# A change to a kernel

A Trainium2 kernel in Tile for eight cores. Each change is traced through the code before it is run; then its result is given, and at the end why.

## The inputs

From the reference program:

~~~python
kernel_name = 'mk_adj_ffn_d1_adj_r2_b4e8ac'
~~~

The reference program's inputs, by name, type and shape, before any split over the cores:

~~~text
x: bfloat16 [128, 64, 128]
adj: bfloat16 [128, 64, 64]
L0_gnn_W_rel: bfloat16 [128, 128]
L0_gnn_b_rel: bfloat16 [128]
L0_gnn_W_root: bfloat16 [128, 128]
L0_gnn_ln_gamma: bfloat16 [128]
L0_gnn_ln_beta: bfloat16 [128]
L0_ffn_Wg: bfloat16 [8, 128]
L0_ffn_bg: bfloat16 [8]
L0_ffn_W1: bfloat16 [8, 512, 128]
L0_ffn_b1: bfloat16 [8, 512]
L0_ffn_W2: bfloat16 [8, 128, 512]
L0_ffn_b2: bfloat16 [8, 128]
~~~

## The kernel

This version passes the check below.

~~~python
from contextlib import ExitStack
from concourse import bass, mybir
from concourse.masks import make_identity
FP32 = mybir.dt.float32
BF16 = mybir.dt.bfloat16
ALU = mybir.AluOpType
ACTF = mybir.ActivationFunctionType
AX = mybir.AxisListType
P = 128
NT = 8
G = 4
TPG = 2
GT = TPG * P
E = 8
HC = 4
EPS = 1e-5
def input_shard_spec():
    ax = ("core_a", "core_b", "hbm")
    return {
        "x": (ax, None, None),
        "adj": (ax, None, None),
        "L0_ffn_W1": (ax, None, None),
        "L0_ffn_W2": (ax, None, None),
        "L0_ffn_b1": (ax, None),
    }
def kernel(tc, ins, outs):
    nc = tc.nc
    with ExitStack() as ctx:
        ctx.enter_context(tc.manual_schedule())
        const = ctx.enter_context(tc.sbuf_pool(name="const", bufs=1))
        work = ctx.enter_context(tc.sbuf_pool(name="work", bufs=2))
        small = ctx.enter_context(tc.sbuf_pool(name="small", bufs=2))
        hpool = ctx.enter_context(tc.sbuf_pool(name="hpool", bufs=9))
        ps_up = ctx.enter_context(tc.psum_pool(name="ps_up", bufs=4))
        ps_acc = ctx.enter_context(tc.psum_pool(name="ps_acc", bufs=2))
        ps_m = ctx.enter_context(tc.psum_pool(name="ps_m", bufs=2))
        dram = ctx.enter_context(tc.tile_pool(name="dram", bufs=1, space=bass.MemoryType.DRAM))
        x_sb = const.tile([P, NT, P], BF16, name="x_sb")
        gb = const.tile([P, 2], BF16, name="gb")
        wcat = const.tile([P, 2, P], BF16, name="wcat")
        adj_sb = const.tile([P, NT, P], BF16, name="adj_sb")
        w1n = const.tile([P, HC, P], BF16, name="w1n")
        w2n = const.tile([P, P, HC], BF16, name="w2n")
        pad = const.tile([P, 4, P], BF16, name="pad")
        wg_sb = const.tile([E, P + 1], BF16, name="wg_sb")
        eps_t = const.tile([P, 2], FP32, name="eps_t")
        gbf = const.tile([P, 2], FP32, name="gbf")
        wgp = const.tile([P, 2, P], BF16, name="wgp")
        wgd = const.tile([E, P], FP32, name="wgd")
        wgT = const.tile([P, 2, E], BF16, name="wgT")
        ident = const.tile([P, P], BF16, name="ident")
        adjT = const.tile([P, NT, P], BF16, name="adjT")
        b1n = const.tile([P, HC], BF16, name="b1n")
        w1p = const.tile([P, HC, P], BF16, name="w1p")
        w1s = const.tile([P, HC * P], BF16, name="w1s")
        w2s = const.tile([P, HC * P], BF16, name="w2s")
        wT1 = const.tile([P, E, HC * P], BF16, name="wT1")
        wT2 = const.tile([P, E, HC * P], BF16, name="wT2")
        zt_bufs = [const.tile([P, 2 + 2 * (k == 2), P], BF16, name=f"zb{k}") for k in range(3)]
        cc_bufs = [const.tile([P, 2 + 2 * (k == 2), P], BF16, name=f"cb{k}") for k in range(3)]
        xv = ins["x"][:, :, :].flatten().rearrange("(t p d) -> p t d", p=P, d=P)
        av = ins["adj"][:, :, :].rearrange("(t b) i j -> b i t j", b=2)
        mine = const.tile([P, NT, P], BF16, name="mine")
        every = [const.tile([P, 8, 2 if g < 3 else 1, P], BF16, name=f"every{g}") for g in range(G + 1)]
        cc = ctx.enter_context(tc.collective(replica_groups=[list(range(8))],
                                             shared_outs=[ev[:] for ev in every] + [wT1[:], wT2[:]], sems=G + 3))
        zero = const.tile([P, 4, P], BF16, name="zero")
        nc.sync.dma_start(out=x_sb[:, 0:2, :], in_=xv[:, 0:2, :])
        nc.scalar.dma_start(out=w1n[:], in_=ins["L0_ffn_W1"][0].rearrange("(p c) d -> p c d", c=HC))
        make_identity(nc, ident[:])
        nc.gpsimd.dma_start(out=gb[:, 0:1], in_=ins["L0_gnn_ln_gamma"][:].unsqueeze(1))
        nc.gpsimd.dma_start(out=gb[:, 1:2], in_=ins["L0_gnn_ln_beta"][:].unsqueeze(1))
        nc.gpsimd.dma_start(out=wg_sb[:, 0:P], in_=ins["L0_ffn_Wg"][:, :])
        nc.gpsimd.dma_start(out=wg_sb[:, P:P + 1], in_=ins["L0_ffn_bg"][:].unsqueeze(1))
        nc.vector.memset(zero[:], 0.0)
        nc.vector.memset(pad[:], 0.0)
        nc.vector.memset(adj_sb[:], 0.0)
        nc.vector.memset(pad[0:1, 0, :], 1.0)
        nc.vector.memset(eps_t[:, 0:1], EPS)
        nc.vector.memset(eps_t[:, 1:2], EPS * EPS)
        nc.vector.memset(wgp[:], 0.0)
        for k in range(2):
            nc.vector.memset(zt_bufs[k][:], 1.0)
            nc.vector.memset(cc_bufs[k][:], 0.0)
        nc.scalar.dma_start(out=x_sb[:, 2:4, :], in_=xv[:, 2:4, :])
        nc.scalar.preload_act_table_set("natural_log_exp_and_others")
        nc.sync.dma_start(out=b1n[:], in_=ins["L0_ffn_b1"][0].rearrange("(p c) -> p c", c=HC))
        nc.sync.dma_start(out=w2n[:], in_=ins["L0_ffn_W2"][0].rearrange("d (p c) -> d p c", c=HC))
        nc.sync.dma_start(out=adj_sb[0:64, :, 0:64], in_=av[0])
        nc.sync.dma_start(out=adj_sb[64:128, :, 64:128], in_=av[1])
        nc.sync.dma_start(out=wcat[:, 0, :], in_=ins["L0_gnn_W_rel"][:, :])
        nc.sync.dma_start(out=wcat[:, 1, :], in_=ins["L0_gnn_W_root"][:, :])
        nc.sync.dma_start(out=pad[0:1, 1, :], in_=ins["L0_gnn_b_rel"][:].unsqueeze(0))
        nc.sync.dma_start(out=x_sb[:, 4:NT, :], in_=xv[:, 4:NT, :])
        nc.sync.dma_start(out=pad[0:E, 2, :], in_=ins["L0_ffn_b2"][:, :])
        nc.gpsimd.tensor_copy(gbf[:], gb[:])
        nc.gpsimd.tensor_tensor(out=w1p[:, :, 0:P - 1], in0=w1n[:, :, 0:P - 1],
                                in1=w1n[:, :, P - 1:P].to_broadcast([P, HC, P - 1]), op=ALU.subtract)
        nc.gpsimd.tensor_copy(w1p[:, :, P - 1:P], b1n[:].unsqueeze(2))
        def warm(n):
            w = ps_up.tile([P, 4, P], FP32, name="pup")
            for _ in range(n):
                nc.tensor.matmul(w[:], lhsT=zero[:, 0, :], rhs=zero[:], start=True, stop=True)
        warm(7)
        def prep_gate_a():
            nc.vector.tensor_scalar(out=wgd[:], in0=wg_sb[:, 0:P], scalar1=wg_sb[:, P - 1:P], scalar2=None,
                                    op0=ALU.subtract)
            nc.vector.tensor_copy(wgd[:, P - 1:P], wg_sb[:, P:P + 1])
            nc.vector.tensor_copy(wgp[0:E, 0, :], wgd[:])
            nc.vector.tensor_tensor(out=wgp[0:E, 1, :], in0=wgd[:], in1=wgp[0:E, 0, :], op=ALU.subtract)
        def prep_gate_b():
            pwg = ps_up.tile([P, 2, P], BF16, name="pup")
            nc.tensor.transpose(pwg[:, 0, :], wgp[:, 0, :], ident[:])
            nc.tensor.transpose(pwg[:, 1, :], wgp[:, 1, :], ident[:])
            nc.vector.tensor_copy(wgT[:], pwg[:, :, 0:E])
        def prep_adj(t0, n, eng):
            pa = ps_up.tile([P, n, P], BF16, name="pup")
            for k in range(n):
                nc.tensor.transpose(pa[:, k, :], adj_sb[:, t0 + k, :], ident[:])
            if eng:
                nc.scalar.copy(adjT[:, t0:t0 + n, :], pa[:])
            else:
                nc.vector.tensor_copy(adjT[:, t0:t0 + n, :], pa[:])
        load = {"a": 0.0, "v": 0.0}
        def ld(a=0.0, v=0.0):
            load["a"] += a
            load["v"] += v
        def evac_copy(dst, src, eng=None):
            if eng is None:
                eng = "a" if load["a"] + 0.48 <= load["v"] + 0.35 else "v"
            if eng == "a":
                ld(a=0.48)
                nc.scalar.copy(dst, src)
            else:
                ld(v=0.35)
                nc.vector.tensor_copy(dst, src)
        def prep_w2(eng):
            pw = ps_up.tile([P, HC, P], BF16, name="pup")
            for c in range(HC):
                nc.tensor.transpose(pw[:, c, :], w2n[:, :, c], ident[:])
            evac_copy(w2s[:], pw[:].rearrange("p c q -> p (c q)"), eng)
        def prep_w1(eng):
            pw = ps_up.tile([P, HC, P], BF16, name="pup")
            for c in range(HC):
                nc.tensor.transpose(pw[:, c, :], w1p[:, c, :], ident[:])
            evac_copy(w1s[:], pw[:].rearrange("p c q -> p (c q)"), eng)
        def ln_stats(src, n, tag):
            st = small.tile([P, n, 6], FP32, name="st" + tag)
            mv = small.tile([P, n, 2], FP32, name="mv" + tag)
            for t in range(n):
                nc.vector.bn_stats(out=st[:, t, :], in_=src[:, t, :])
            for t in range(n):
                nc.vector.bn_aggr(out=mv[:, t, :], in_=st[:, t, :])
            return mv
        def front(k, t0, n, res):
            sfx = str(n)
            psA, nmA = (ps_acc, "acc") if k == 1 else (ps_m, "pm")
            psB, nmB = (ps_up, "pup") if k == 1 else (ps_m, "pm")
            early = nc.vector if k == 0 else nc.gpsimd
            xg = x_sb[:, t0:t0 + n, :]
            mv = ln_stats(xg, n, "a" + sfx)
            ld(v=0.28 * n)
            yield
            if k == 2:
                yield
            ld(a=0.7)
            lnv = small.tile([P, 2, n], FP32, name="lnv" + sfx)
            rr = small.tile([P, 2, n], FP32, name="rr" + sfx)
            nc.scalar.activation(lnv[:, 1, :], mv[:, :, 1], ACTF.Ln, bias=eps_t[:, 1:2], scale=1.0 + EPS)
            nc.scalar.activation(rr[:, 1, :], lnv[:, 1, :], ACTF.Exp, scale=-0.5)
            nc.scalar.activation(lnv[:, 0, :], mv[:, :, 1], ACTF.Ln, bias=eps_t[:, 0:1], scale=1.0)
            nc.scalar.activation(rr[:, 0, :], lnv[:, 0, :], ACTF.Exp, scale=-0.5)
            yield
            hn = work.tile([P, n, P], BF16, name="hn" + sfx)
            for t in range(n):
                nc.vector.tensor_scalar(out=hn[:, t, :], in0=xg[:, t, :], scalar1=mv[:, t, 0:1],
                                        scalar2=rr[:, 1, t:t + 1], op0=ALU.subtract, op1=ALU.mult)
            if k == 2:
                ld(v=0.9)
                yield
            yield
            pt = psA.tile([P, n, P], BF16, name=nmA)
            for t in range(n):
                nc.tensor.transpose(pt[:, t, :], hn[:, t, :], ident[:])
            yield
            ld(a=0.2 + 0.11 * n)
            hT = work.tile([P, n, P], BF16, name="hT" + sfx)
            if k == 0:
                nc.vector.tensor_scalar(out=hT[:], in0=pt[:], scalar1=gbf[:, 0:1], scalar2=gbf[:, 1:2], op0=ALU.mult, op1=ALU.add)
            else:
                nc.scalar.activation(hT[:], pt[:], ACTF.Identity, bias=gbf[:, 1:2], scale=gbf[:, 0:1])
            yield
            ab = small.tile([P, 3, n], FP32, name="ab" + sfx)
            early.tensor_scalar(out=ab[:, 0, :], in0=rr[:, 0, :], scalar1=1.0, scalar2=1.0, op0=ALU.mult, op1=ALU.add)
            if k == 0:
                nc.vector.scalar_tensor_tensor(out=ab[:, 2, :], in0=rr[:, 0, :], scalar=-1.0, in1=mv[:, :, 0], op0=ALU.mult, op1=ALU.mult)
            else:
                nc.gpsimd.tensor_tensor(out=ab[:, 1, :], in0=rr[:, 0, :], in1=mv[:, :, 0], op=ALU.mult)
                nc.gpsimd.tensor_scalar(out=ab[:, 2, :], in0=ab[:, 1, :], scalar1=-1.0, scalar2=0.0, op0=ALU.mult, op1=ALU.add)
            s = work.tile([P, n, P], FP32, name="s" + sfx)
            for t in range(n):
                early.tensor_scalar(out=s[:, t, :], in0=xg[:, t, :], scalar1=ab[:, 0, t:t + 1],
                                    scalar2=ab[:, 2, t:t + 1], op0=ALU.mult, op1=ALU.add)
            yield
            pu = psA.tile([P, n, P], FP32, name=nmA)
            for t in range(n):
                nc.tensor.matmul(pu[:, t, :], lhsT=hT[:, t, :], rhs=wcat[:, 0, :], start=(t == 0), stop=(t == n - 1))
            pc = psA.tile([P, n, P], FP32, name=nmA)
            for t in range(n):
                nc.tensor.matmul(pc[:, t, :], lhsT=hT[:, t, :], rhs=wcat[:, 1, :], start=(t == 0), stop=False)
            for t in range(n):
                nc.tensor.matmul(pc[:, t, :], lhsT=pad[:, 0, :], rhs=pad[:, 1, :], start=False, stop=False)
            yield
            ld(a=0.05 + 0.11 * n)
            u = work.tile([P, n, P], BF16, name="u" + sfx)
            nc.scalar.copy(u[:], pu[:])
            yield
            for t in range(n):
                nc.tensor.matmul(pc[:, t, :], lhsT=adjT[:, t0 + t, :], rhs=u[:, t, :], start=False, stop=(t == n - 1))
            yield
            y = work.tile([P, n, P], FP32, name="y" + sfx, bufs=2)
            nc.vector.scalar_tensor_tensor(out=y[:], in0=pc[:], scalar=0.0, in1=s[:], op0=ALU.max, op1=ALU.add)
            mv2 = ln_stats(y, n, "b" + sfx)
            ld(v=0.43 * n)
            yield
            if k == 2:
                yield
            ld(a=0.3)
            ln2 = small.tile([P, n], FP32, name="ln2" + sfx)
            nc.scalar.activation(ln2[:], mv2[:, :, 1], ACTF.Ln, bias=eps_t[:, 0:1], scale=1.0)
            r2 = small.tile([P, n], FP32, name="r2" + sfx)
            nc.scalar.activation(r2[:], ln2[:], ACTF.Exp, scale=-0.5)
            yield
            z = zt_bufs[k]
            for t in range(n):
                nc.vector.tensor_scalar(out=z[:, t, 0:P - 1], in0=y[:, t, 0:P - 1], scalar1=mv2[:, t, 0:1],
                                        scalar2=r2[:, t:t + 1], op0=ALU.subtract, op1=ALU.mult)
            ld(v=0.26 * n)
            if k == 2:
                yield
            yield
            pz = psB.tile([P, n, P], BF16, name=nmB)
            for t in range(n):
                nc.tensor.transpose(pz[:, t, :], z[:, t, :], ident[:])
            yield
            ld(a=0.05 + 0.11 * n)
            zT = work.tile([P, n * P], BF16, name="zT" + sfx)
            nc.scalar.copy(zT[:], pz[:].rearrange("p t q -> p (t q)"))
            for j in range(n // 2):
                res[j]["zT"] = zT[:, j * GT:(j + 1) * GT]
                res[j]["y"] = y[:, 2 * j:2 * j + 2, :]
            yield
            pg = psB.tile([P, n, E], FP32, name=nmB)
            for t in range(n):
                for j in range(2):
                    nc.tensor.matmul(pg[:, t, :], lhsT=zT[:, t * P:(t + 1) * P], rhs=wgT[:, j, :],
                                     start=(t == 0 and j == 0), stop=(t == n - 1 and j == 1))
            yield
            ld(v=0.35)
            mx = small.tile([P, n, 8], FP32, name="mx" + sfx)
            for t in range(n):
                nc.vector.max(out=mx[:, t, :], in_=pg[:, t, :])
            dd = small.tile([P, n, E], FP32, name="dd" + sfx)
            nc.vector.tensor_tensor(out=dd[:], in0=pg[:], in1=mx[:, :, 0:1].to_broadcast([P, n, E]), op=ALU.subtract)
            mk = small.tile([P, n, E], FP32, name="mk" + sfx)
            nc.vector.tensor_tensor(out=mk[:], in0=pg[:], in1=mx[:, :, 1:2].to_broadcast([P, n, E]), op=ALU.is_ge)
            yield
            ex = small.tile([P, n, E], FP32, name="ex" + sfx)
            nc.scalar.activation(ex[:], dd[:], ACTF.Exp)
            yield
            ld(v=0.4)
            em = small.tile([P, n, E], FP32, name="em" + sfx)
            nc.vector.tensor_tensor(out=em[:], in0=ex[:], in1=mk[:], op=ALU.mult)
            sm = small.tile([P, n], FP32, name="sm" + sfx)
            nc.vector.reduce_sum(out=sm[:], in_=em[:], axis=AX.X)
            rs = small.tile([P, n], FP32, name="rs" + sfx)
            nc.vector.reciprocal(rs[:], sm[:])
            c = cc_bufs[k]
            if k == 0:
                c32 = small.tile([P, n, E], FP32, name="c32" + sfx)
                nc.vector.tensor_tensor(out=c32[:], in0=em[:], in1=rs[:].unsqueeze(2).to_broadcast([P, n, E]), op=ALU.mult)
                nc.vector.tensor_copy(c[:, :, 0:E], c32[:])
                res[0]["c"] = c32
            else:
                nc.vector.tensor_tensor(out=c[:, :, 0:E], in0=em[:], in1=rs[:].unsqueeze(2).to_broadcast([P, n, E]), op=ALU.mult)
            yield
            pct = ps_up.tile([P, n, P], BF16, name="pup")
            for t in range(n):
                nc.tensor.transpose(pct[:, t, :], c[:, t, :], ident[:])
            yield
            ld(v=0.2)
            cT = work.tile([P, n * P], BF16, name="cT" + sfx)
            nc.vector.tensor_copy(cT[:], pct[:].rearrange("p t q -> p (t q)"))
            for j in range(n // 2):
                res[j]["cT"] = cT[:, j * GT:(j + 1) * GT]
            yield
            if k > 0:
                cd = dram.tile([E, n * P], BF16, name=f"cd{k}")
                nc.sync.dma_start(out=cd[:], in_=cT[0:E, :])
                for j in range(n // 2):
                    cbc = work.tile([P, E, GT], BF16, name="cbc", bufs=3)
                    for q in range(2):
                        nc.sync.dma_start(out=cbc[:, 4 * q:4 * q + 4, :],
                                          in_=cd[4 * q:4 * q + 4, j * GT:(j + 1) * GT].partition_broadcast(P))
                    res[j]["cbc"] = cbc
                yield
        def scale_z(g, k):
            r = res[g]
            load["v"] += 0.34
            if k == 0:
                r["zc"] = work.tile([P, E, GT], BF16, name="zc")
            nc.vector.tensor_tensor(out=r["zc"][:, 2 * k:2 * k + 2, :], in0=r["zT"].unsqueeze(1).to_broadcast([P, 2, GT]),
                                    in1=r["cbc"][:, 2 * k:2 * k + 2, :], op=ALU.mult)
        def relu_evac(dst, src):
            if load["a"] + 0.48 <= load["v"] + 0.6:
                ld(a=0.48)
                nc.scalar.activation(dst, src, ACTF.Relu)
            else:
                ld(v=0.6)
                nc.vector.tensor_scalar(out=dst, in0=src, scalar1=0.0, scalar2=None, op0=ALU.max)
        def up(e, rhs):
            h = hpool.tile([P, HC, GT], BF16, name="h")
            for j in range(2):
                pu = ps_up.tile([P, 2, GT], FP32, name="pup")
                for c in range(2):
                    nc.tensor.matmul(pu[:, c, :], lhsT=wT1[:, e, (2 * j + c) * P:(2 * j + c + 1) * P], rhs=rhs, start=(c == 0), stop=(c == 1))
                relu_evac(h[:, 2 * j:2 * j + 2, :], pu[:])
            return h
        def up1(e, rhs):
            h = hpool.tile([P, HC, P], BF16, name="h1")
            pu = ps_up.tile([P, HC, P], FP32, name="pup")
            for c in range(HC):
                nc.tensor.matmul(pu[:, c, :], lhsT=wT1[:, e, c * P:(c + 1) * P], rhs=rhs, start=(c == 0), stop=(c == HC - 1))
            relu_evac(h[:], pu[:])
            return h
        def ffn0(r):
            hs = {}
            accs = work.tile([P, TPG, P], FP32, name="accs", bufs=1)
            def down(e):
                pd = ps_acc.tile([P, TPG, P], FP32, name="acc")
                for c in range(HC):
                    for t in range(TPG):
                        nc.tensor.matmul(pd[:, t, :], lhsT=hs[e][:, c, t * P:(t + 1) * P], rhs=wT2[:, e, c * P:(c + 1) * P],
                                         start=(c == 0 and t == 0), stop=(c == HC - 1 and t == TPG - 1))
                prev = r["y"] if e == 0 else accs
                load["v"] += 0.55
                for t in range(TPG):
                    nc.vector.scalar_tensor_tensor(out=accs[:, t, :], in0=pd[:, t, :], scalar=r["c"][:, t, e:e + 1],
                                                   in1=prev[:, t, :], op0=ALU.mult, op1=ALU.add)
            for e in range(E):
                hs[e] = up(e, r["zT"])
                yield
                if e >= 2:
                    down(e - 2)
                    yield
            down(E - 2)
            yield
            down(E - 1)
            pb = ps_acc.tile([P, TPG, P], FP32, name="acc")
            for t in range(TPG):
                nc.tensor.matmul(pb[:, t, :], lhsT=r["cT"][:, t * P:(t + 1) * P], rhs=pad[:, 2, :], start=(t == 0), stop=(t == TPG - 1))
            nc.vector.tensor_tensor(out=mine[:, 0:TPG, :], in0=pb[:], in1=accs[:], op=ALU.add)
            yield
        def ffn(t0, n, r, j0):
            accs = ps_acc.tile([P, n, P], FP32, name="acc")
            zc = r["zc"]
            hs = {}
            def down(e):
                for c in range(HC):
                    for t in range(n):
                        nc.tensor.matmul(accs[:, t, :], lhsT=hs[e][:, c, t * P:(t + 1) * P], rhs=wT2[:, e, c * P:(c + 1) * P],
                                         start=False, stop=(e == E - 1 and c == HC - 1 and t == n - 1))
            lag = 2 if n == 2 else 3
            for e in range(E):
                rhs = zc[:, e, j0 * P:(j0 + n) * P]
                hs[e] = up(e, rhs) if n == 2 else up1(e, rhs)
                if e == 1:
                    for t in range(n):
                        nc.tensor.matmul(accs[:, t, :], lhsT=r["cT"][:, (j0 + t) * P:(j0 + t + 1) * P], rhs=pad[:, 2, :],
                                         start=(t == 0), stop=False)
                yield
                if e >= lag:
                    down(e - lag)
                    yield
            for e in range(E - lag, E):
                down(e)
                yield
            nc.vector.tensor_tensor(out=mine[:, t0:t0 + n, :], in0=accs[:], in1=r["y"][:, j0:j0 + n, :], op=ALU.add)
            ld(v=0.1 + 0.13 * n)
            yield
        def step(gen, n=1):
            for _ in range(n):
                if next(gen, "end") == "end":
                    return False
            return True
        res = [{} for _ in range(G)]
        f = [front(0, 0, 2, res[0:1]), front(1, 2, 2, res[1:2]), front(2, 4, 4, res[2:4])]
        V, PL = nc.vector, nc.gpsimd
        step(f[0], 2)
        step(f[1], 2)
        step(f[0], 2)
        prep_w1("a")
        winc = [0, 0]
        winc[0] = cc.remote_dma_broadcast_einops(wT1[:], w1s[:], remote_sem=cc.sems[G + 1], repeat="R p f -> S p R f")
        prep_adj(0, 2, 1)
        step(f[1], 2)
        step(f[0], 1)
        step(f[0], 2)
        step(f[0], 1)
        prep_w2("a")
        winc[1] = cc.remote_dma_broadcast_einops(wT2[:], w2s[:], remote_sem=cc.sems[G + 2], repeat="R p f -> S p R f")
        step(f[1], 2)
        nc.gpsimd.memset(zt_bufs[2][:], 1.0)
        nc.gpsimd.memset(cc_bufs[2][:], 0.0)
        step(f[0], 1)
        prep_adj(2, 2, 1)
        step(f[1], 2)
        warm(2)
        step(f[0], 1)
        step(f[1], 1)
        warm(3)
        step(f[0], 1)
        prep_gate_a()
        step(f[0], 2)
        prep_gate_b()
        step(f[0], 1)
        step(f[1], 1)
        warm(1)
        step(f[0], 2)
        step(f[1], 1)
        cc.wait_inc(cc.sems[G + 1], winc[0], acquire=[wT1[:]])
        cc.wait_inc(cc.sems[G + 2], winc[1], acquire=[wT2[:]])
        load["a"] = load["v"] = 0.0
        ov = outs[0][:, :, :].flatten().rearrange("(r t p d) -> p r t d", r=8, t=NT, p=P)
        chunks = [(0, 2), (2, 2), (4, 2), (6, 1), (7, 1)]
        inc = {}
        def send(j):
            t0, n = chunks[j]
            inc[j] = cc.remote_dma_broadcast_einops(every[j][:], mine[:, t0:t0 + n, :],
                                                    remote_sem=cc.sems[j], repeat="R p t d -> S p R t d")
        def store(j):
            t0, n = chunks[j]
            cc.wait_inc(cc.sems[j], inc[j], acquire=[every[j][:]])
            for t in range(n):
                nc.sync.dma_start(out=ov[:, :, t0 + t, :], in_=every[j][:, :, t, :])
        k = 0
        fg = ffn0(res[0])
        while step(fg):
            if k < 2:
                step(f[0])
            step(f[1])
            if k >= 1:
                step(f[2])
            if k == 3:
                prep_adj(4, 4, 1)
                ld(a=0.48)
            if k == 5:
                step(f[0], 2)
            k += 1
        step(f[1], 100)
        scale_z(1, 0)
        scale_z(1, 1)
        for i, (t0, n) in enumerate(chunks[1:], 1):
            g = min(i, 3)
            fg = ffn(t0, n, res[g], i - g)
            k = 0
            while step(fg):
                step(f[2])
                if i < 4 and k in (0, 3):
                    scale_z(g, 2 + k // 3)
                if i < 3 and k in (10, 12):
                    scale_z(i + 1, (k - 10) // 2)
                if k == 2:
                    send(i - 1)
                if k == 10:
                    store(i - 1)
                k += 1
        send(G)
        store(G)
~~~

## The check

Each version is built for the chip and then run in the instruction-level simulator with its race detector on. The run must end, and the outputs must be finite and agree with the reference within bounds. A version can fail by a data race, a semaphore race, a deadlock, NaN or inf, wrong values, a read of memory that it has not written, or a refusal by the build. The simulator fills memory that was never written with NaN and refuses most reads of bytes that still belong to an earlier tile. Tile gives a tile its slot at its first write; tiles of one tag take their slots in the order in which the code first writes them, while other ready work may be reordered; a deadlock over slots is found when the kernel is built.

## Change 1, to the kernel above

~~~diff
--- before.py
+++ after.py
@@ -50,6 +50,7 @@
         wgT = const.tile([P, 2, E], BF16, name="wgT")
         ident = const.tile([P, P], BF16, name="ident")
         adjT = const.tile([P, NT, P], BF16, name="adjT")
+        sel = const.tile([P, E, P], BF16, name="sel")
         b1n = const.tile([P, HC], BF16, name="b1n")
         w1p = const.tile([P, HC, P], BF16, name="w1p")
         w1s = const.tile([P, HC * P], BF16, name="w1s")
@@ -78,6 +79,8 @@
         nc.vector.memset(pad[0:1, 0, :], 1.0)
         nc.vector.memset(eps_t[:, 0:1], EPS)
         nc.vector.memset(eps_t[:, 1:2], EPS * EPS)
+        mhalf = const.tile([P, 4], FP32, name="mhalf")
+        nc.vector.memset(mhalf[:], -0.5)
         nc.vector.memset(wgp[:], 0.0)
         for k in range(2):
             nc.vector.memset(zt_bufs[k][:], 1.0)
@@ -94,20 +97,21 @@
         nc.sync.dma_start(out=x_sb[:, 4:NT, :], in_=xv[:, 4:NT, :])
         nc.sync.dma_start(out=pad[0:E, 2, :], in_=ins["L0_ffn_b2"][:, :])
         nc.gpsimd.tensor_copy(gbf[:], gb[:])
-        nc.gpsimd.tensor_tensor(out=w1p[:, :, 0:P - 1], in0=w1n[:, :, 0:P - 1],
-                                in1=w1n[:, :, P - 1:P].to_broadcast([P, HC, P - 1]), op=ALU.subtract)
-        nc.gpsimd.tensor_copy(w1p[:, :, P - 1:P], b1n[:].unsqueeze(2))
+        def prep_sub():
+            nc.vector.tensor_tensor(out=w1p[:, :, 0:P - 1], in0=w1n[:, :, 0:P - 1],
+                                    in1=w1n[:, :, P - 1:P].to_broadcast([P, HC, P - 1]), op=ALU.subtract)
+            nc.vector.tensor_copy(w1p[:, :, P - 1:P], b1n[:].unsqueeze(2))
         def warm(n):
             w = ps_up.tile([P, 4, P], FP32, name="pup")
             for _ in range(n):
                 nc.tensor.matmul(w[:], lhsT=zero[:, 0, :], rhs=zero[:], start=True, stop=True)
         warm(7)
         def prep_gate_a():
-            nc.vector.tensor_scalar(out=wgd[:], in0=wg_sb[:, 0:P], scalar1=wg_sb[:, P - 1:P], scalar2=None,
+            nc.gpsimd.tensor_scalar(out=wgd[:], in0=wg_sb[:, 0:P], scalar1=wg_sb[:, P - 1:P], scalar2=None,
                                     op0=ALU.subtract)
-            nc.vector.tensor_copy(wgd[:, P - 1:P], wg_sb[:, P:P + 1])
-            nc.vector.tensor_copy(wgp[0:E, 0, :], wgd[:])
-            nc.vector.tensor_tensor(out=wgp[0:E, 1, :], in0=wgd[:], in1=wgp[0:E, 0, :], op=ALU.subtract)
+            nc.gpsimd.tensor_copy(wgd[:, P - 1:P], wg_sb[:, P:P + 1])
+            nc.gpsimd.tensor_copy(wgp[0:E, 0, :], wgd[:])
+            nc.gpsimd.tensor_tensor(out=wgp[0:E, 1, :], in0=wgd[:], in1=wgp[0:E, 0, :], op=ALU.subtract)
         def prep_gate_b():
             pwg = ps_up.tile([P, 2, P], BF16, name="pup")
             nc.tensor.transpose(pwg[:, 0, :], wgp[:, 0, :], ident[:])
@@ -152,10 +156,11 @@
             for t in range(n):
                 nc.vector.bn_aggr(out=mv[:, t, :], in_=st[:, t, :])
             return mv
+        slack = [False]
         def front(k, t0, n, res):
             sfx = str(n)
-            psA, nmA = (ps_acc, "acc") if k == 1 else (ps_m, "pm")
-            psB, nmB = (ps_up, "pup") if k == 1 else (ps_m, "pm")
+            psA, nmA = (ps_acc, "acc") if k >= 1 else (ps_m, "pm")
+            psB, nmB = (ps_m, "pm")
             early = nc.vector if k == 0 else nc.gpsimd
             xg = x_sb[:, t0:t0 + n, :]
             mv = ln_stats(xg, n, "a" + sfx)
@@ -163,13 +168,13 @@
             yield
             if k == 2:
                 yield
-            ld(a=0.7)
+            ld(a=0.3)
             lnv = small.tile([P, 2, n], FP32, name="lnv" + sfx)
             rr = small.tile([P, 2, n], FP32, name="rr" + sfx)
             nc.scalar.activation(lnv[:, 1, :], mv[:, :, 1], ACTF.Ln, bias=eps_t[:, 1:2], scale=1.0 + EPS)
             nc.scalar.activation(rr[:, 1, :], lnv[:, 1, :], ACTF.Exp, scale=-0.5)
-            nc.scalar.activation(lnv[:, 0, :], mv[:, :, 1], ACTF.Ln, bias=eps_t[:, 0:1], scale=1.0)
-            nc.scalar.activation(rr[:, 0, :], lnv[:, 0, :], ACTF.Exp, scale=-0.5)
+            nc.gpsimd.tensor_scalar(out=lnv[:, 0, :], in0=mv[:, :, 1], scalar1=EPS, scalar2=0.0, op0=ALU.add, op1=ALU.add)
+            nc.gpsimd.tensor_tensor(out=rr[:, 0, :], in0=lnv[:, 0, :], in1=mhalf[:, 0:n], op=ALU.pow)
             yield
             hn = work.tile([P, n, P], BF16, name="hn" + sfx)
             for t in range(n):
@@ -179,6 +184,8 @@
                 ld(v=0.9)
                 yield
             yield
+            if slack[0]:
+                yield
             pt = psA.tile([P, n, P], BF16, name=nmA)
             for t in range(n):
                 nc.tensor.transpose(pt[:, t, :], hn[:, t, :], ident[:])
@@ -202,6 +209,8 @@
                 early.tensor_scalar(out=s[:, t, :], in0=xg[:, t, :], scalar1=ab[:, 0, t:t + 1],
                                     scalar2=ab[:, 2, t:t + 1], op0=ALU.mult, op1=ALU.add)
             yield
+            if slack[0]:
+                yield
             pu = psA.tile([P, n, P], FP32, name=nmA)
             for t in range(n):
                 nc.tensor.matmul(pu[:, t, :], lhsT=hT[:, t, :], rhs=wcat[:, 0, :], start=(t == 0), stop=(t == n - 1))
@@ -219,11 +228,16 @@
                 nc.tensor.matmul(pc[:, t, :], lhsT=adjT[:, t0 + t, :], rhs=u[:, t, :], start=False, stop=(t == n - 1))
             yield
             y = work.tile([P, n, P], FP32, name="y" + sfx, bufs=2)
-            nc.vector.scalar_tensor_tensor(out=y[:], in0=pc[:], scalar=0.0, in1=s[:], op0=ALU.max, op1=ALU.add)
-            mv2 = ln_stats(y, n, "b" + sfx)
-            ld(v=0.43 * n)
-            yield
-            if k == 2:
+            st2 = small.tile([P, n, 6], FP32, name="stb" + sfx)
+            mv2 = small.tile([P, n, 2], FP32, name="mvb" + sfx)
+            for t in range(0, n, 2):
+                nc.vector.scalar_tensor_tensor(out=y[:, t:t + 2, :], in0=pc[:, t:t + 2, :], scalar=0.0, in1=s[:, t:t + 2, :],
+                                               op0=ALU.max, op1=ALU.add)
+                for j in range(t, t + 2):
+                    nc.vector.bn_stats(out=st2[:, j, :], in_=y[:, j, :])
+                for j in range(t, t + 2):
+                    nc.vector.bn_aggr(out=mv2[:, j, :], in_=st2[:, j, :])
+                ld(v=0.9)
                 yield
             ld(a=0.3)
             ln2 = small.tile([P, n], FP32, name="ln2" + sfx)
@@ -239,6 +253,8 @@
             if k == 2:
                 yield
             yield
+            if slack[0]:
+                yield
             pz = psB.tile([P, n, P], BF16, name=nmB)
             for t in range(n):
                 nc.tensor.transpose(pz[:, t, :], z[:, t, :], ident[:])
@@ -250,6 +266,8 @@
                 res[j]["zT"] = zT[:, j * GT:(j + 1) * GT]
                 res[j]["y"] = y[:, 2 * j:2 * j + 2, :]
             yield
+            if slack[0]:
+                yield
             pg = psB.tile([P, n, E], FP32, name=nmB)
             for t in range(n):
                 for j in range(2):
@@ -284,6 +302,8 @@
             else:
                 nc.vector.tensor_tensor(out=c[:, :, 0:E], in0=em[:], in1=rs[:].unsqueeze(2).to_broadcast([P, n, E]), op=ALU.mult)
             yield
+            if slack[0]:
+                yield
             pct = ps_up.tile([P, n, P], BF16, name="pup")
             for t in range(n):
                 nc.tensor.transpose(pct[:, t, :], c[:, t, :], ident[:])
@@ -299,18 +319,26 @@
                 nc.sync.dma_start(out=cd[:], in_=cT[0:E, :])
                 for j in range(n // 2):
                     cbc = work.tile([P, E, GT], BF16, name="cbc", bufs=3)
-                    for q in range(2):
+                    for q in range(k == 1, 2):
                         nc.sync.dma_start(out=cbc[:, 4 * q:4 * q + 4, :],
                                           in_=cd[4 * q:4 * q + 4, j * GT:(j + 1) * GT].partition_broadcast(P))
                     res[j]["cbc"] = cbc
                 yield
-        def scale_z(g, k):
+        def scale_z(g, q):
             r = res[g]
-            load["v"] += 0.34
-            if k == 0:
+            if "zc" not in r:
                 r["zc"] = work.tile([P, E, GT], BF16, name="zc")
-            nc.vector.tensor_tensor(out=r["zc"][:, 2 * k:2 * k + 2, :], in0=r["zT"].unsqueeze(1).to_broadcast([P, 2, GT]),
-                                    in1=r["cbc"][:, 2 * k:2 * k + 2, :], op=ALU.mult)
+            if g == 0 or (g == 1 and q < 2):
+                ld(v=0.6)
+                pb = ps_up.tile([P, 2, GT], FP32, name="pup")
+                for j in range(2):
+                    nc.tensor.matmul(pb[:, j, :], lhsT=sel[:, 2 * q + j, :], rhs=r["cT"], start=(j == 0), stop=(j == 1))
+                by = pb[:]
+            else:
+                ld(v=0.34)
+                by = r["cbc"][:, 2 * q:2 * q + 2, :]
+            nc.vector.tensor_tensor(out=r["zc"][:, 2 * q:2 * q + 2, :], in0=r["zT"].unsqueeze(1).to_broadcast([P, 2, GT]),
+                                    in1=by, op=ALU.mult)
         def relu_evac(dst, src):
             if load["a"] + 0.48 <= load["v"] + 0.6:
                 ld(a=0.48)
@@ -335,20 +363,30 @@
             return h
         def ffn0(r):
             hs = {}
+            S = 4
             accs = work.tile([P, TPG, P], FP32, name="accs", bufs=1)
+            acc = []
             def down(e):
-                pd = ps_acc.tile([P, TPG, P], FP32, name="acc")
+                if e < S:
+                    dst = ps_m.tile([P, TPG, P], FP32, name="pm")
+                else:
+                    dst = acc[0]
                 for c in range(HC):
                     for t in range(TPG):
-                        nc.tensor.matmul(pd[:, t, :], lhsT=hs[e][:, c, t * P:(t + 1) * P], rhs=wT2[:, e, c * P:(c + 1) * P],
-                                         start=(c == 0 and t == 0), stop=(c == HC - 1 and t == TPG - 1))
-                prev = r["y"] if e == 0 else accs
-                load["v"] += 0.55
-                for t in range(TPG):
-                    nc.vector.scalar_tensor_tensor(out=accs[:, t, :], in0=pd[:, t, :], scalar=r["c"][:, t, e:e + 1],
-                                                   in1=prev[:, t, :], op0=ALU.mult, op1=ALU.add)
+                        nc.tensor.matmul(dst[:, t, :], lhsT=hs[e][:, c, t * P:(t + 1) * P], rhs=wT2[:, e, c * P:(c + 1) * P],
+                                         start=(e < S and c == 0 and t == 0), stop=((e < S or e == E - 1) and c == HC - 1 and t == TPG - 1))
+                if e < S:
+                    ld(v=0.55)
+                    prev = r["y"] if e == 0 else accs
+                    for t in range(TPG):
+                        nc.vector.scalar_tensor_tensor(out=accs[:, t, :], in0=dst[:, t, :], scalar=r["c"][:, t, e:e + 1],
+                                                       in1=prev[:, t, :], op0=ALU.mult, op1=ALU.add)
             for e in range(E):
-                hs[e] = up(e, r["zT"])
+                if e == S:
+                    acc.append(ps_acc.tile([P, TPG, P], FP32, name="acc"))
+                    for t in range(TPG):
+                        nc.tensor.matmul(acc[0][:, t, :], lhsT=r["cT"][:, t * P:(t + 1) * P], rhs=pad[:, 2, :], start=(t == 0), stop=False)
+                hs[e] = up(e, r["zT"] if e < S else r["zc"][:, e, :])
                 yield
                 if e >= 2:
                     down(e - 2)
@@ -356,10 +394,7 @@
             down(E - 2)
             yield
             down(E - 1)
-            pb = ps_acc.tile([P, TPG, P], FP32, name="acc")
-            for t in range(TPG):
-                nc.tensor.matmul(pb[:, t, :], lhsT=r["cT"][:, t * P:(t + 1) * P], rhs=pad[:, 2, :], start=(t == 0), stop=(t == TPG - 1))
-            nc.vector.tensor_tensor(out=mine[:, 0:TPG, :], in0=pb[:], in1=accs[:], op=ALU.add)
+            nc.vector.tensor_tensor(out=mine[:, 0:TPG, :], in0=acc[0][:], in1=accs[:], op=ALU.add)
             yield
         def ffn(t0, n, r, j0):
             accs = ps_acc.tile([P, n, P], FP32, name="acc")
@@ -396,40 +431,42 @@
         res = [{} for _ in range(G)]
         f = [front(0, 0, 2, res[0:1]), front(1, 2, 2, res[1:2]), front(2, 4, 4, res[2:4])]
         V, PL = nc.vector, nc.gpsimd
+        def bcast_w(j, dst, src):
+            return cc.remote_dma_broadcast_einops(dst[:], src[:], remote_sem=cc.sems[G + 1 + j], repeat="R p f -> S p R f")
         step(f[0], 2)
+        prep_sub()
+        prep_w1("a")
         step(f[1], 2)
         step(f[0], 2)
-        prep_w1("a")
-        winc = [0, 0]
-        winc[0] = cc.remote_dma_broadcast_einops(wT1[:], w1s[:], remote_sem=cc.sems[G + 1], repeat="R p f -> S p R f")
+        prep_gate_a()
+        w1inc = bcast_w(0, wT1, w1s)
         prep_adj(0, 2, 1)
+        step(f[0], 1)
         step(f[1], 2)
-        step(f[0], 1)
         step(f[0], 2)
         step(f[0], 1)
         prep_w2("a")
-        winc[1] = cc.remote_dma_broadcast_einops(wT2[:], w2s[:], remote_sem=cc.sems[G + 2], repeat="R p f -> S p R f")
+        w2inc = bcast_w(1, wT2, w2s)
+        step(f[0], 1)
         step(f[1], 2)
         nc.gpsimd.memset(zt_bufs[2][:], 1.0)
         nc.gpsimd.memset(cc_bufs[2][:], 0.0)
+        nc.gpsimd.memset(sel[:], 0.0)
+        nc.gpsimd.tensor_copy(sel[0:E, :, :], ident[0:E, 0:E].unsqueeze(2).to_broadcast([E, E, P]))
+        prep_gate_b()
         step(f[0], 1)
         prep_adj(2, 2, 1)
         step(f[1], 2)
-        warm(2)
         step(f[0], 1)
         step(f[1], 1)
-        warm(3)
-        step(f[0], 1)
-        prep_gate_a()
+        warm(4)
         step(f[0], 2)
-        prep_gate_b()
         step(f[0], 1)
         step(f[1], 1)
-        warm(1)
         step(f[0], 2)
         step(f[1], 1)
-        cc.wait_inc(cc.sems[G + 1], winc[0], acquire=[wT1[:]])
-        cc.wait_inc(cc.sems[G + 2], winc[1], acquire=[wT2[:]])
+        cc.wait_inc(cc.sems[G + 1], w1inc, acquire=[wT1[:]])
+        cc.wait_inc(cc.sems[G + 2], w2inc, acquire=[wT2[:]])
         load["a"] = load["v"] = 0.0
         ov = outs[0][:, :, :].flatten().rearrange("(r t p d) -> p r t d", r=8, t=NT, p=P)
         chunks = [(0, 2), (2, 2), (4, 2), (6, 1), (7, 1)]
@@ -445,31 +482,36 @@
                 nc.sync.dma_start(out=ov[:, :, t0 + t, :], in_=every[j][:, :, t, :])
         k = 0
         fg = ffn0(res[0])
+        step(f[0], 1)
         while step(fg):
-            if k < 2:
-                step(f[0])
+            if k == 0:
+                step(f[0], 1)
+            if k == 2:
+                step(f[0], 3)
+            if k in (3, 5):
+                scale_z(0, 2 + (k - 3) // 2)
             step(f[1])
-            if k >= 1:
-                step(f[2])
+            if k == 1:
+                slack[0] = True
             if k == 3:
                 prep_adj(4, 4, 1)
                 ld(a=0.48)
-            if k == 5:
-                step(f[0], 2)
+            if k >= 1:
+                step(f[2])
+            if k in (14, 15):
+                scale_z(1, k - 14)
             k += 1
         step(f[1], 100)
-        scale_z(1, 0)
-        scale_z(1, 1)
         for i, (t0, n) in enumerate(chunks[1:], 1):
             g = min(i, 3)
             fg = ffn(t0, n, res[g], i - g)
             k = 0
             while step(fg):
-                step(f[2])
+                step(f[2], 2)
                 if i < 4 and k in (0, 3):
                     scale_z(g, 2 + k // 3)
-                if i < 3 and k in (10, 12):
-                    scale_z(i + 1, (k - 10) // 2)
+                if i < 3 and k in (14, 15):
+                    scale_z(i + 1, k - 14)
                 if k == 2:
                     send(i - 1)
                 if k == 10:
~~~

### Trace

1. Hunks in order.
 - `sel` [P,8,128] BF16 (2 KiB per partition) and `mhalf` [P,4] FP32 are added to `const`.
 - The W1 subtraction moves from gpsimd to vector inside `prep_sub`; `prep_gate_a` moves from vector to gpsimd.
 - `front`: psA is tag "acc" for k>=1, psB is always "pm"; `rr[:,0,:]` now comes from a gpsimd add and `ALU.pow`; `slack` adds yields; the y statistics run in pairs of tiles.
 - `cbc` loads only q=1 when k==1. `scale_z` gains a PSUM path through `sel`.
 - `ffn0`: experts 0..3 go through "pm"; experts 4..7 and the b2 bias accumulate in one "acc" tile.
 - The driver order, the warm counts and the `scale_z` trip numbers change. Weight semaphores stay G+1 and G+2.

2. Weight preparation. `prep_sub()` precedes `prep_w1("a")`, so w1p is fully written (columns 0..126, then 127) before its transposes. `w1inc = bcast_w(0, wT1, w1s)` follows the evacuation into w1s. `cc.wait_inc(cc.sems[G + 1], w1inc, acquire=[wT1[:]])` still precedes `ffn0`. Index j gives sems 5 and 6 out of G+3=7, so nothing is shared with sends 0..4.

3. Gate preparation on gpsimd. All operands are SBUF: wg_sb, wgd, wgp. The PSUM work stays in `prep_gate_b` on PE and vector. `wgT` is written there, ahead of f[0]'s `pg`. Producers on another engine are ordered by Tile's dependencies. No PSUM operand reaches gpsimd, which the Trainium skill forbids.

4. The power. `lnv[:,0,:] = var + EPS`, then `pow` with -0.5 gives (var+EPS)^-0.5, the same value as exp(-0.5*ln(var+EPS)). The base is positive. `mhalf[:, 0:n]` has n at most 4 and is filled by `nc.vector.memset(mhalf[:], -0.5)`. Whether gpsimd accepts `pow` in a tensor_tensor is something the Trainium skill does not say; this stays a residual risk, with no printed line against it.

5. `sel`. Memset to zero, then `sel[0:E] = ident[0:E,0:E]` broadcast along the last dimension, so sel[k,e,p]=1 only when k=e. The matmul with `lhsT=sel[:, e, :]`, `rhs=r["cT"]` gives cT[e,col] on every partition. Rows of cT above 7 are transposes of `cc_bufs` columns set to zero. `pb` is [P,2,256] FP32 = 2048 bytes, one bank; start only at j=0, and j=1 overwrites cleared columns. The vector multiply has one PSUM input (`by`) and one SBUF input. Legal.

6. f[0] by hand. Before the loop it has made 16 yields; the extra `step(f[0], 1)` makes 17 (`ex`). zT came at yield 14, before `up(0, r["zT"])`. At k=0 yield 18 sets `res[0]["c"]`, before `down(0)` in trip 3. At k=1 `slack[0] = True`. At k=2 three steps run: the slack yield, `pct`, `cT`. So `res[0]["cT"]` exists for `scale_z(0,2)` at k=3. The acc bias at e==4 runs in trip 6. zc experts 4,5 are written at k=3 and 6,7 at k=5; they are read at trips 6, 8, 10 and 12. zc[:,0:4] of group 0 is never read.

7. f[1]. It enters with 11 yields. k=0 z, k=1 pz, k=2 zT, k=3 slack, k=4 pg, k=7 c, k=8 slack, k=9 pct, k=10 cT, k=11 the DMAs. `ffn0` yields 16 times: trips 0..13 from the expert loop, 14 after `down(6)`, 15 after the sum. So both `scale_z(1, k - 14)` calls run with cT and zT present. They take the PSUM path, so the unloaded `cbc[:,0:4]` is not read; q=2,3 read `cbc[:,4:8]`, which `range(k == 1, 2)` loads.

8. f[2]. First step at k=1; pt at k=7, hT at k=8, ab and s at k=9, slack at k=10, pu and pc at k=11, u at k=12, adjacency at k=13, y halves at k=14 and 15. adjT 4..7 is written at k=3. Fifteen resumed yields remain, two per `ffn` trip, so cbc and cT are ready by k=7 of the first `ffn`. `scale_z(2,0..1)` runs at k=14,15 of its 17 trips, and group 3 likewise in the second. Each lands before its `up`.

9. "pm" slots (2). f[1]'s pz is freed by zT at trip 2; down(0) at trip 3; pg is live in trips 4..5; down(1) at trip 5 takes the other slot; down(2), down(3) follow. Each down tile is read at once by vector. Two slots suffice; f[2]'s pz and pg come later.

10. "acc" slots (2). `acc[0]` is first written in trip 6 and last read in trip 15. f[2]'s pt takes the other slot and frees it through hT. At trip 11 pu takes that slot and pc finds none free: acc[0] and pu are both live, and `nc.scalar.copy(u[:], pu[:])` is written only in trip 12. Does pc wait for ever? pc needs pu's release; u needs only pu's matmuls and a "u4" slot, which is free. up(7) and its relu, written between pc and u, do not depend on pc. They use "pup", so first-write order within "acc" does not bind them.

11. The cycle would exist only if both of these engines kept written order: up(7) behind pc on PE, its relu ahead of u on ScalarE. The stated rule orders first writes per tag and lets other ready work move, so u can run, pu is released and pc gets the slot. Even if pc waited for acc[0], downs 5..7 do not depend on pc. What `manual_schedule()` does to that freedom is not printed. No proven cycle, but the tightest place.

12. `ffn0` arithmetic. Experts 0..3 add c*(relu(z W1) W2) onto y in `accs`. acc[0] starts with the b2 bias (start at t=0 only), then downs 4..7 use start=False on scaled z. Since c is nonnegative, relu(c*z W1)=c*relu(z W1), and the ones column of z carries b1. The sum goes to `mine[:, 0:TPG, :]`, sent at k=2 of the first `ffn`. The values match.

13. zc slots (2). Group 2's first write, at k=14 of `ffn` 1, needs group 0's, last read by `up(7)` in trip 12. Group 3's needs group 1's, finished by then. The paired y loop covers t=0,2 for n=4 and t=0 for n=2.

14. Weighing. All new reads have earlier writers, the new semaphore names map to the same counters, and the values agree. The riskiest new access is pc's first write with both "acc" slots taken; `nc.scalar.copy(u[:], pu[:])`, which depends on nothing after pu, closes it under the stated reordering. Second is the gpsimd `pow`. The forecast is a pass, with a slot deadlock as the main alternative.

Verdict before the run: it passes the check (chance of passing: 66 in 100).

### Result

The version deadlocked.

~~~text
concourse.bass_interp.DeadlockException: Deadlock detected!
Tile acc_592 (needed by I-593, InstMatmult from kernel.py::219) is waiting for a slot of tag 'acc' (without tag= or offset=, a tile's tag is its name) of pool 'ps_acc' (bufs=2); all of that tag's slots are held by acc_493, acc_587.
If the tiles on a line above must be live at the same time, raise bufs= for their tag or give some of them another tag.
Core 0, ins I-594, InstMatmult from kernel.py::219 deadlocked waiting for instruction I-593, InstMatmult from kernel.py::219 to start in instruction I-594
Core 0, ins I-595, InstMatmult from kernel.py::219 deadlocked waiting for instruction I-594, InstMatmult from kernel.py::219 to start in instruction I-595
Core 0, ins I-597, InstMatmult from kernel.py::221 deadlocked waiting for instruction I-593, InstMatmult from kernel.py::219 to start in instruction I-597
Core 0, ins I-597, InstMatmult from kernel.py::221 deadlocked waiting for instruction I-595, InstMatmult from kernel.py::219 to start in instruction I-597
Core 0, ins I-597, InstMatmult from kernel.py::221 deadlocked waiting for instruction I-596, InstMatmult from kernels/tile_own_4
~~~

## Trying a fix

The message says that acc_592, needed by I-593, finds both "acc" slots held by acc_493 and acc_587. From the code these are likely f[2]'s pc, ffn0's acc[0] and f[2]'s pu. acc[0] is first written in trip 6 and read by the sum in trip 15. pu and pc are written in trip 11, but u, which frees pu, is written in trip 12 after up(7). up(7)'s matmuls stand behind pc on TensorE; likely one of its relus stands ahead of u on ScalarE, which closes the cycle if engines keep written order. The message is cut after I-597. The changed `if k >= 1` brought f[2] into "acc". A repair must give pu and pc two slots. "pm" has them: down(3) ends in trip 9 and pt in trip 8.

~~~diff
--- before.py
+++ after.py
@@ -160,5 +160,5 @@
         def front(k, t0, n, res):
             sfx = str(n)
-            psA, nmA = (ps_acc, "acc") if k >= 1 else (ps_m, "pm")
+            psA, nmA = (ps_acc, "acc") if k == 1 else (ps_m, "pm")
             psB, nmB = (ps_m, "pm")
             early = nc.vector if k == 0 else nc.gpsimd
~~~

In "pm", pt comes after down(2) in trip 7 and is freed by hT in trip 8; down(3) is read in trip 9, so pu and pc find two free slots. pu is freed in trip 12 and pc in trip 15, before pz and pg. "acc" then holds only acc[0] in the loop. No space is added, and [P,4,P] FP32 still fills one bank. The remaining risk is a fault that the deadlock hid, such as the gpsimd power or a race. Chance of passing: 88 in 100.

The patched version passed the check.

The run confirms that moving the tiles back to "pm" cures the deadlock and that it hid no second fault from the check; the patched version was not run on a chip. It does not show which relu closed the cycle. The "likely" relu was read from the code, beyond the printed lines. The try's "A repair must give pu and pc two slots" is too strict: by the code, writing `u` between `pu` and `pc` would free `pu`'s slot for `pc`. That order was not run. The patch gives up only the "acc" placement of `front(2, …)`; `psB` and `ffn0` keep the change. No other place needs mending.

## Why change 1 failed

The message's rule decides: a third live tile of a tag with `bufs=2` waits, and here each engine kept written order, so the slot's release had to be reachable in that order. By the `ld` sums, a = 7.93 and v = 8.09 before `up(7)`; 8.41 <= 8.69 sends its first relu to ScalarE. Before the change, `if k == 1` kept `front(2, …)` in "pm", and `ffn0` alone used "acc" in that loop.

On a chip. The build stops while the instructions are being ordered, so no program exists and nothing reaches a chip.

The trace in hindsight. Step 10 found the pair and the full pool, and then dropped it because `up(7)` and its relu "do not depend on pc". They depend on it by position in the engines' queues.

Step 11 even wrote out this cycle, then closed it with "other ready work move, so u can run". That freedom was assumed in a kernel that opens with `tc.manual_schedule()`, whose effect the step itself called unprinted. Its fallback, that "downs 5..7 do not depend on pc", fails the same way: they follow `pc` on TensorE.

Summing the `ld` calls through trip 11 would have placed the relu. Step 14 then called the closure good. The counts in steps 6 to 8 hold. The gpsimd `pow` doubted in step 4 is unchanged in the patched version, which passed.

To carry over. When a change adds or moves tiles in a tag, count the live tiles at each first write. If the tag is full, find the instruction that frees a slot. Where the engines keep written order, follow it through every engine's queue, including what a load balancer puts ahead of it.
